# A change to a kernel

A Trainium2 kernel in raw Bass. Each change is traced through the code before it is run; then its result is given, and at the end why.

## The inputs

The reference program's inputs, by name, type and shape:

~~~text
x: float32 [32, 128, 1024]
ctx_4096: float32 [32, 128, 1024]
L0_xattn_Wq: float32 [64, 128]
L0_xattn_bq: float32 [64]
L0_xattn_Wk: float32 [64, 128]
L0_xattn_bk: float32 [64]
L0_xattn_Wv: float32 [128, 128]
L0_xattn_bv: float32 [128]
L0_ffn_weight: float32 [1024, 1024]
L0_ffn_bias: float32 [1024]
L0_ffn_gate_w: float32 [8, 1024]
L0_ffn_in_channel_scale: float32 [8, 1024]
L0_ffn_out_channel_scale: float32 [8, 1024]
L1_xattn_Wq: float32 [1024, 1024]
L1_xattn_bq: float32 [1024]
L1_xattn_Wk: float32 [1024, 1024]
L1_xattn_bk: float32 [1024]
L1_ffn_A: float32 [8, 16, 1024]
L1_ffn_B: float32 [8, 1024, 16]
L1_ffn_Wr: float32 [8, 1024]
L1_ffn_br: float32 [8]
~~~

## The kernel

This version passes the check below. Parts that the changes do not touch are left out, as marked.

~~~python
from contextlib import ExitStack
import concourse.bass as bass
from concourse import mybir
F32 = mybir.dt.float32
F32R = mybir.dt.float32r
ALU = mybir.AluOpType
ACT = mybir.ActivationFunctionType
AX_X = mybir.AxisListType.X
P = 128
HALF = 512
EPS = 1e-5
class Steps:
    def __init__(self, sem, per):
        self.sem, self.per = sem, per
    def begin(self, b):
        self.base, self.n = b * self.per, 0
# ... lines 17 to 20 left out
    def end(self):
        assert self.n == self.per, (self.n, self.per)
def build(nc, x, ctx_, wq0, bq0, wk0, bk0, wv0, bv0, w_ffn, b_ffn, gate, ics, ocs,
          wq1, bq1, wk1, bk1, a1, b1, wr1, br1, out):
    NB, S, D = x.shape
    DQK = wq0.shape[0]
# ... lines 27 to 29 left out
    T = D // P
# ... lines 31 to 34 left out
    with top:
# ... lines 36 to 39 left out
        ident = sb("ident", [P, P])
        ones = sb("ones", [P, T])
        minus_half = sb("minus_half", [P, 1])
        wqT = sb("wqT", [P, P])
        wkT = sb("wkT", [P, P])
        wvT = sb("wvT", [P, P])
        bq_col = sb("bq_col", [P, 1])
        bk_col = sb("bk_col", [P, 1])
# ... lines 48 to 51 left out
        ocs3 = sb("ocs3", [96, D], F32R)
# ... lines 53 to 60 left out
        with ExitStack() as tmp:
# ... lines 62 to 87 left out
            with nc.Block() as block:
                @block.sync
                def _(sp):
# ... lines 91 to 100 left out
                    ):
                        sp.dma_start(dst, src).then_inc(small_in, 16)
                        n_small += 1
                    assert n_small == 14
                    sp.dma_start(a_nat[:, :], a1.rearrange("h r d -> (h r) d")).then_inc(low_in, 16)
                    for h in range(E):
                        sp.dma_start(b_nat[:, :, h, :], b1[h].rearrange("(t p) r -> p t r", p=P)).then_inc(low_in, 16)
                    sp.wait_ge(zeroed, 2)
                    for k in range(3):
                        sp.dma_start(ics_f[32 * k:32 * k + E, :], ics).then_inc(scales_in, 16)
                        sp.dma_start(ocs_f[32 * k:32 * k + E, :], ocs).then_inc(scales_in, 16)
                    sp.dma_start(wf_nat[:, :, :], w_ffn.rearrange("(t p) h -> p t h", p=P)).then_inc(ffn_in, 16)
                @block.gpsimd
                def _(pool):
                    nc.gpsimd.memset(ident[:, :], 0.0).then_inc(ident_made, 1)
# ... lines 116 to 133 left out
                def _(dve):
# ... lines 135 to 138 left out
                    nc.vector.tensor_copy(ocs3[:, :], ocs_f[:, :]).then_inc(split, 1)
                    dve.wait_ge(split, 2)
                    for hi, full in ((ics3, query_bias), (ocs3, ocs_f)):
                        nc.vector.tensor_tensor(hi[64:96, :], full[64:96, :], hi[64:96, :].bitcast(F32), ALU.subtract).then_inc(split, 1)
# ... lines 143 to 171 left out
                def _(pe):
                    pe.wait_ge(ident_made, 2)
                    pe.wait_ge(small_in, 14 * 16)
                    for n, (kind, i) in enumerate(groups):
# ... lines 176 to 197 left out
                        elif kind == "sign":
                            if i == 0:
                                pe.wait_ge(ffn_in, 16)
                            for j in range(4):
                                to = 4 * (i % 2) + j
                                last = nc.tensor.transpose(s[:, j * P:(j + 1) * P],
                                                           wf_nat[:, to, (i // 2) * P:(i // 2 + 1) * P], ident[:, :])
                        elif kind == "m":
# ... lines 206 to 211 left out
                        elif kind == "rows":
                            for t in range(T):
                                last = nc.tensor.matmul(s[:, :], bq1_col[:, t:t + 1].to_broadcast([P, P]),
                                                        wk_nat[:, t, i * HALF:(i + 1) * HALF], start=t == 0, stop=t == T - 1)
                        else:
# ... lines 217 to 220 left out
                            for t in range(T):
                                last = nc.tensor.matmul(s[:, T:T + 1], bq1_col[:, t:t + 1].to_broadcast([P, P]),
                                                        bk1_col[:, t:t + 1], start=t == 0, stop=t == T - 1)
                        last.then_inc(filled, 1)
        c_in = sb("c_in", [P, D])
        xn = sb("xn", [P, D])
        v_hi = sb("v_hi", [P, T, P], F32R)
        v_lo = sb("v_lo", [P, T, P], F32R)
        q_hl = sb("q_hl", [P, D], F32R)
        q_hm = sb("q_hm", [DQK + 1, D], F32R)
        k_hh = sb("k_hh", [P, D], F32R)
        k_l1 = sb("k_l1", [DQK + 1, D], F32R)
        cT = sb("cT", [P, T, P])
        neg_max = sb("neg_max", [P, DQK + T])
# ... lines 235 to 237 left out
        p_sum = sb("p_sum", [P, D])
# ... lines 239 to 241 left out
        den_inv = sb("den_inv", [P, T])
        den_rows = sb("den_rows", [P, D])
        res = sb("res", [P, D])
        xn_c = sb("xn_c", [P, D])
        xnT = sb("xnT", [P, T, P])
        y_hi = sb("y_hi", [P, T, P], F32R)
        y_lo = sb("y_lo", [P, T, P], F32R)
# ... lines 249 to 265 left out
        route3T = sb("route3T", [96, P], F32R)
# ... lines 267 to 275 left out
        scores = [psum(f"scores{i}", [P, D]) for i in range(2)]
        acc = psum("acc", [P, D])
        shared = [psum(f"shared{i}", [P, HALF]) for i in range(2)]
        const_made = sem("const_made")
        c_loaded = sem("c_loaded")
        xn_loaded = sem("xn_loaded")
# ... lines 282 to 287 left out
        cT_done = sem("cT_done")
        q_done = sem("q_done")
        k_done = sem("k_done")
        v_done = sem("v_done")
        maxscores_done = sem("maxscores_done")
        kw_done = sem("kw_done")
# ... lines 294 to 296 left out
        den_done = sem("den_done")
        den_turned = sem("den_turned")
        kwT_done = sem("kwT_done")
        xnT_done = [None] + [sem(f"xnT_done{i}") for i in (1, 2, 3)]
        route_done = sem("route_done")
        routeT_done = sem("routeT_done")
        iscale_done = sem("iscale_done")
        oscale_done = sem("oscale_done")
        ffn_done = sem("ffn_done")
# ... lines 306 to 311 left out
        cT_a_ready = sem("cT_a_ready")
        cT_b_ready = sem("cT_b_ready")
        k_hi_ready = sem("k_hi_ready")
        q_hi_ready = sem("q_hi_ready")
        q_ready = sem("q_ready")
        k_ready = sem("k_ready")
        v_hi_ready = sem("v_hi_ready")
        v_ready = sem("v_ready")
        row_max = sem("row_max")
        kw_ready = sem("kw_ready")
        max_ready = sem("max_ready")
        exp_ready = sem("exp_ready")
        p_hi_ready = sem("p_hi_ready")
        p_lo_ready = sem("p_lo_ready")
        p_summed = sem("p_summed")
        den_inv_ready = sem("den_inv_ready")
        den_rows_ready = sem("den_rows_ready")
        x1_ready = sem("x1_ready")
# ... lines 330 to 338 left out
        y_ready = sem("y_ready")
        y_hi_ready = sem("y_hi_ready")
        y_lo_ready = sem("y_lo_ready")
# ... lines 342 to 350 left out
        lowT_ready = sem("lowT_ready")
        out_ready = sem("out_ready")
        dve_prepare = Steps(sem("dve_prepare"), 2)
# ... lines 354 to 357 left out
        def half(h):
            return slice(h * HALF, (h + 1) * HALF)
        def tile4(buf, h):
            return buf[:, 4 * h:4 * h + 4, :].rearrange("p t c -> p (t c)")
        def nth(per, b, n):
            if isinstance(b, int):
                return max(0, per * min(b, NB - 1) + n)
            return b * per + n
# ... lines 366 to 372 left out
        with nc.Block() as block:
            @block.sync
            def _(sp):
# ... lines 376 to 382 stand in the diff
                    if attend:
                        sp.wait_ge(normed[1], nth(1, a - 1, 1))
                        sp.wait_ge(biased, nth(1, a - 1, 1))
                        sp.dma_start(x1[:, :], x[a]).then_inc(x1_loaded, 16)
                    if chain:
                        sp.wait_ge(att_done, nth(2, c - 1, 2))
                        sp.dma_start(c_val[:, :], ctx_[c]).then_inc(val_loaded, 16)
                        sp.wait_ge(out_ready, nth(2, c, 2))
                        sp.dma_start(out[c], result[:, :]).then_inc(stored, 16)
                iterations(sp, body)
                sp.wait_ge(stored, 16 * NB)
            @block.gpsimd
            def _(pool):
                def norm_scale(i, b):
                    pool.wait_ge(var_ready[i], nth(1, b, 1))
                    pool.wait_ge(normed[i], nth(1, b - 1, 1))
                    pool_norm[i].begin(b)
                    pool_norm[i].chain(pool, nc.gpsimd.tensor_tensor(rstd[i][:, :], var_eps[i][:, :], minus_half[:, :], ALU.pow))
                    nc.gpsimd.tensor_tensor(shift[i][:, :], neg_mean[i][:, :], rstd[i][:, :], ALU.mult).then_inc(shift_ready[i], 1)
                    pool_norm[i].end()
                def body(k, prepare, attend, chain):
                    b, a, c = k, k - 1, k - 2
                    if chain:
                        pool.wait_ge(x1_ready, nth(2, c, 2))
                        pool.wait_ge(out_ready, nth(2, c - 1, 2))
                        nc.gpsimd.tensor_tensor(res[:, :], x1[:, :], bias_rows[:, :], ALU.add).then_inc(biased, 1)
                    if prepare:
                        norm_scale(0, b)
                    for s in range(T):
                        if attend and s >= 1:
                            pool.wait_ge(exp_ready, nth(8, a, s + 1))
                            if s == 1:
                                pool.wait_ge(den_done, nth(1, a - 1, 1))
                                nc.gpsimd.tensor_tensor(p_sum[:, :], prob[0][:, :], prob[1][:, :], ALU.add).then_inc(p_summed, 1)
                            else:
                                pool.wait_ge(p_summed, nth(7, a, s - 1))
                                nc.gpsimd.tensor_tensor(p_sum[:, :], p_sum[:, :], prob[s % 2][:, :], ALU.add).then_inc(p_summed, 1)
# ... lines 420 to 423 left out
                    if attend:
# ... lines 425 to 427 left out
            def _(act):
                def normalize(i, b, to, src):
                    act.wait_ge(shift_ready[i], nth(1, b, 1))
                    nc.scalar.activation(to[:, :], src[:, :], ACT.Identity, bias=shift[i][:, :],
                                         scale=rstd[i][:, :]).then_inc(normed[i], 1)
                def transposed_half(i, c):
                    act.wait_ge(xnT_done[i], nth(2, c, 1))
                    nc.scalar.activation(tile4(xnT, 0), shared[0][:, :], ACT.Identity).then_inc(xnT_a_ready[i], 1)
                def body(k, prepare, attend, chain):
                    b, a, c = k, k - 1, k - 2
                    if chain:
                        act.wait_ge(xnT_done[3], nth(2, c - 1, 2))
                        normalize(1, c, xn_c, x1)
                        act.wait_ge(low_done, nth(1, c - 1, 1))
                        transposed_half(1, c)
                    if attend:
                        act.wait_ge(kw_done, nth(2, a, 1))
                        act.wait_ge(kwT_done, nth(2, a - 1, 2))
                        nc.scalar.activation(kw[:, half(0)], acc[:, half(0)], ACT.Identity).then_inc(kw_ready, 1)
                    if prepare:
                        normalize(0, b, xn, xn)
                    if chain:
                        act.wait_ge(r_max_ready, nth(1, c, 1))
                        nc.scalar.activation(r_exp[0][:, :], shared[0][:, 0:E], ACT.Exp, bias=r_max[0][:, :],
                                             accum_out=r_sum[0][:, :]).then_inc(r_exp_ready, 1)
                        act.wait_ge(routeT_done, nth(1, c, 1))
                        act.wait_ge(oscale_done, nth(2, c - 1, 2))
                        nc.scalar.activation(route3T[:, :], shared[1][0:96, 0:P], ACT.Identity).then_inc(routeT_ready, 1)
                        for h in range(2):
                            act.wait_ge(y_ready, nth(2, c, h + 1))
                            act.wait_ge(ffn_done, nth(2, c - 1, 2))
                            nc.scalar.activation(tile4(y_hi, h), tile4(xnT, h), ACT.Identity).then_inc(y_hi_ready, 1)
                    if attend:
                        act.wait_ge(kw_done, nth(2, a, 2))
                        nc.scalar.activation(kw[:, half(1)], acc[:, half(1)], ACT.Identity).then_inc(kw_ready, 1)
                    if chain:
                        for h in range(2):
                            act.wait_ge(oscale_done, nth(2, c, h + 1))
                            act.wait_ge(x2_ready, nth(2, c - 1, 2))
                            nc.scalar.activation(oscale[:, half(h)], shared[h][:, :], ACT.Identity).then_inc(oscale_ready, 1)
                    if attend:
                        for h in range(2):
                            act.wait_ge(max_turned, nth(2, a, h + 1))
                            nc.scalar.activation(q_hm[DQK:DQK + 1, half(h)], scores[0][DQK:DQK + 1, half(h)],
                                                 ACT.Identity).then_inc(max_ready, 1)
                    for s in range(T):
                        if attend:
                            act.wait_ge(scores_done, nth(8, a, s + 1))
                            act.wait_ge(p_lo_ready, nth(8, a, s - 1))
                            act.wait_ge(p_summed, nth(7, a, (-1, 0, 1)[s] if s < 3 else s - 2))
                            nc.scalar.activation(prob[s % 2][:, :], scores[s % 2][:, :], ACT.Exp).then_inc(exp_ready, 1)
                        if chain and s == 3:
                            act.wait_ge(xnT_done[1], nth(2, c, 2))
                            normalize(2, c, xn_c, res)
                        if chain and s == 5:
                            act.wait_ge(y_lo_ready, nth(2, c, 2))
                            transposed_half(2, c)
                        if chain and s == 6:
                            act_chain.begin(c)
                            act.wait_ge(s_max_ready, nth(1, c, 1))
                            act_chain.chain(act, nc.scalar.activation(r_bias[:, :], r_max[1][:, :], ACT.Identity, scale=SCALE1))
                            act_chain.end()
                            act.wait_ge(attnT_done, nth(1, c - 1, 1))
                            nc.scalar.activation(attn[:, :], shared[0][:, 0:P], ACT.Exp, bias=r_bias[:, :], scale=SCALE1,
                                                 accum_out=r_sum[1][:, :]).then_inc(attn_ready, 1)
                        if chain and s == 7:
                            act.wait_ge(attnT_done, nth(1, c, 1))
                            act.wait_ge(att_done, nth(2, c - 1, 2))
                            nc.scalar.activation(attnT[:, :], shared[1][:, 0:P], ACT.Identity).then_inc(attnT_ready, 1)
                    if prepare:
                        for h in range(2):
                            act.wait_ge(q_done, nth(2, b, h + 1))
# ... lines 500 to 523 stand in the diff
                            act.wait_ge(pv_done, nth(8, b - 1, 8))
                            nc.scalar.activation(tile4(v_hi, h), scores[0][:, half(h)], ACT.Identity).then_inc(v_hi_ready, 1)
                    if chain:
# ... lines 527 to 537 stand in the diff
                nc.vector.memset(k_l1[DQK:DQK + 1, :].bitcast(F32), 1.0).then_inc(const_made, 1)
                nc.vector.memset(neg_max[:, :], 0.0).then_inc(const_made, 1)
                nc.vector.memset(route3[:, :].bitcast(F32), 0.0).then_inc(const_made, 1)
                dve.wait_ge(const_made, 3)
                def statistics(steps, i, b, src):
                    dve.wait_ge(shift_ready[i], nth(1, b - 1, 1))
                    nc.vector.bn_stats(stat[i][:, 0:6], src[:, half(0)])
                    steps.chain(dve, nc.vector.bn_stats(stat[i][:, 6:12], src[:, half(1)]))
                    nc.vector.memset(var_eps[i][:, :], EPS)
                    steps.chain(dve, nc.vector.bn_aggr(mean_var[i][:, :], stat[i][:, :]))
                    nc.vector.tensor_scalar(neg_mean[i][:, :], mean_var[i][:, 0:1], -1.0, None, ALU.mult)
                    nc.vector.tensor_tensor(var_eps[i][:, :], mean_var[i][:, 1:2], var_eps[i][:, :], ALU.add).then_inc(var_ready[i], 1)
                def row_maximum(a, t):
                    dve.wait_ge(maxscores_done, nth(8, a, t + 1))
                    dve.wait_ge(max_turned, nth(2, a - 1, 2))
                    nc.vector.tensor_reduce(neg_max[:, DQK + t:DQK + t + 1], scores[t % 2][:, :], AX_X, ALU.max,
                                            negate=True).then_inc(row_max, 1)
                def transposed_half(i, c):
                    dve.wait_ge(xnT_done[i], nth(2, c, 2))
                    nc.vector.tensor_copy(tile4(xnT, 1), shared[1][:, :]).then_inc(xnT_b_ready[i], 1)
                def half_of_x2(c, h):
                    dve.wait_ge(ffn_done, nth(2, c, h + 1))
                    dve.wait_ge(oscale_ready, nth(2, c, h + 1))
                    dve_chain.chain(dve, nc.vector.tensor_tensor(oscale[:, half(h)], shared[h][:, :], oscale[:, half(h)], ALU.mult))
                    nc.vector.tensor_tensor(res[:, half(h)], res[:, half(h)], oscale[:, half(h)], ALU.add).then_inc(x2_ready, 1)
                def body(k, prepare, attend, chain):
                    b, a, c = k, k - 1, k - 2
                    if chain:
                        dve_chain.begin(c)
                    if attend:
# ... lines 568 to 591 stand in the diff
                        dve_chain.chain(dve, nc.vector.tensor_scalar(route[:, :], r_exp[0][:, :], r_inv[0][:, :], None, ALU.mult))
                        dve.wait_ge(routeT_done, nth(1, c - 1, 1))
                        nc.vector.tensor_copy(route3[:, 0:E], route[:, :])
# ... lines 595 to 620 stand in the diff
                            dve.wait_ge(pv_done, nth(8, a, s - 1))
                            nc.vector.tensor_copy(p_hi[s % 2][:, :], prob[s % 2][:, :]).then_inc(p_hi_ready, 1)
# ... lines 623 to 631 stand in the diff
                            transposed_half(2, c)
                        if chain and s == 4:
                            dve.wait_ge(sc1_done, nth(1, c, 1))
                            nc.vector.tensor_reduce(r_max[1][:, :], shared[0][:, 0:P], AX_X, ALU.max,
                                                    negate=True).then_inc(s_max_ready, 1)
                        if chain and s == 6:
                            dve.wait_ge(attn_ready, nth(1, c, 1))
                            dve_chain.chain(dve, nc.vector.reciprocal(r_inv[1][:, :], r_sum[1][:, :]))
                    if chain:
                        for h in range(2):
                            dve.wait_ge(att_done, nth(2, c, h + 1))
                            nc.vector.scalar_tensor_tensor(res[:, half(h)], shared[h][:, :], r_inv[1][:, :], res[:, half(h)],
# ... lines 644 to 649 stand in the diff
                            dve.wait_ge(kwT_done, nth(2, a, h + 1))
                            nc.vector.tensor_tensor(kwT[:, 4 * h:4 * h + 4, :], shared[h][:, :].rearrange("p (t c) -> p t c", t=4),
                                                    key_bias[:, 4 * h:4 * h + 4].unsqueeze(2).to_broadcast([P, 4, P]),
# ... lines 653 to 682 stand in the diff
                        dve.wait_ge(lowT_done, nth(1, c - 1, 1))
# ... lines 684 to 694 stand in the diff
                        for h in range(2):
                            dve.wait_ge(den_rows_ready, nth(2, a, h + 1))
# ... lines 697 to 702 stand in the diff
                    if chain:
                        dve.wait_ge(stored, nth(16, c - 1, 16))
                        for h in range(2):
                            dve.wait_ge(out_done, nth(2, c, h + 1))
                            nc.vector.tensor_tensor(result[:, half(h)], shared[h][:, :], res[:, half(h)], ALU.add).then_inc(out_ready, 1)
                        dve_chain.end()
                iterations(dve, body)
            @block.tensor
            def _(pe):
                mm = nc.tensor.matmul
                pe.wait_ge(const_made, 3)
                def transposes(h, src, semaphore):
                    for j in range(4):
                        t = 4 * h + j
                        last = nc.tensor.transpose(shared[h][:, j * P:(j + 1) * P], src[:, t * P:(t + 1) * P], ident[:, :])
                    last.then_inc(semaphore, 1)
                def query_scores(a, t):
                    if t == 0:
# ... lines 721 to 727 stand in the diff
                    last.then_inc(maxscores_done, 1)
                def keys_through_queries(a, t):
                    h = t // 4
                    if t == 0:
                        pe.wait_ge(x1_ready, nth(2, a - 1, 2))
                        pe.wait_ge(cT_a_ready, nth(1, a, 1))
                        pe.wait_ge(cT_b_ready, nth(1, a, 1))
                    for f in (2 * (t % 4), 2 * (t % 4) + 1):
# ... lines 736 to 746 stand in the diff
                    elif s == 1:
                        pe.wait_ge(row_max, nth(8, a, 8))
                    else:
                        pe.wait_ge(exp_ready, nth(8, a, s - 1))
                    for h in range(2):
                        mm(scores[s % 2][:, half(h)], k_hh[:, s * P:(s + 1) * P], q_hl[:, half(h)], start=True, stop=False)
                        last = mm(scores[s % 2][:, half(h)], k_l1[:, s * P:(s + 1) * P], q_hm[:, half(h)], start=False, stop=True)
                    last.then_inc(scores_done, 1)
                def weigh_values(a, s):
                    if s == 0:
                        pe.wait_ge(kw_ready, nth(2, a, 2))
                        pe.wait_ge(v_ready, nth(2, a, 2))
                    pe.wait_ge(p_hi_ready, nth(8, a, s + 1))
                    pe.wait_ge(p_lo_ready, nth(8, a, s + 1))
                    for v, p, first, end in ((v_hi, p_hi, s == 0, False), (v_lo, p_hi, False, False), (v_hi, p_lo, False, s == T - 1)):
                        for h in range(2):
                            last = mm(acc[:, half(h)], v[:, s, :], p[s % 2][:, half(h)], start=first, stop=end)
                    last.then_inc(pv_done, 1)
                def body(k, prepare, attend, chain):
                    b, a, c = k, k - 1, k - 2
# ... lines 767 to 787 stand in the diff
                                for j in range(4):
                                    f = 4 * h + j
# ... lines 790 to 801 stand in the diff
                            for j in range(4):
                                t = 4 * h + j
                                last = nc.tensor.transpose(scores[0][0:DQK + 1, t * P:(t + 1) * P], neg_max[:, t:t + DQK + 1],
                                                           ident[:, :])
                            last.then_inc(max_turned, 1)
                    if chain:
# ... lines 808 to 820 stand in the diff
                        if chain and s == 3:
                            pe.wait_ge(normed[2], nth(1, c, 1))
                            for h in range(2):
                                transposes(h, xn_c, xnT_done[2])
                        if chain and s == 4:
# ... lines 826 to 829 left out
                            for f in range(T):
                                mm(shared[0][:, 0:P], xnT[:, f, :], kwT[:, f, :], start=f == 0, stop=False)
                            mm(shared[0][:, 0:P], key_col[:, :].to_broadcast([P, P]), ident[:, :], start=False,
                               stop=True).then_inc(sc1_done, 1)
                        if chain and s == 6:
                            pe.wait_ge(attn_ready, nth(1, c, 1))
                            nc.tensor.transpose(shared[1][:, 0:P], attn[:, :], ident[:, :]).then_inc(attnT_done, 1)
                        if prepare and s == 7:
                            pe.wait_ge(c_loaded, nth(16, b, 16))
                            pe.wait_ge(exp_ready, nth(8, a, 7))
                            for h in range(2):
                                mm(scores[0][:, half(h)], wqT[:, :], c_in[:, half(h)], start=True, stop=True).then_inc(q_done, 1)
                        if chain and s == 7:
                            pe.wait_ge(attnT_ready, nth(1, c, 1))
                            pe.wait_ge(val_loaded, nth(16, c, 16))
                            for h in range(2):
# ... lines 846 to 853 stand in the diff
                    if prepare:
# ... lines 855 to 869 stand in the diff
                        for f in range(T):
# ... lines 871 to 881 stand in the diff
                        for h in range(2):
                            for j in range(4):
                                t = 4 * h + j
                                last = mm(scores[0][:, t * P:(t + 1) * P], xn[:, t * P:(t + 1) * P], wvT[:, :], start=True, stop=True)
# ... lines 886 to 908 stand in the diff
        'L0_ffn_weight', 'L0_ffn_bias', 'L0_ffn_gate_w', 'L0_ffn_in_channel_scale', 'L0_ffn_out_channel_scale',
        'L1_xattn_Wq', 'L1_xattn_bq', 'L1_xattn_Wk', 'L1_xattn_bk', 'L1_ffn_A', 'L1_ffn_B', 'L1_ffn_Wr', 'L1_ffn_br']
# ... lines 911 to 924 left out
~~~

## The check

Each version is built for the chip and then run in the instruction-level simulator with its race detector on. The run must end, and the outputs must be finite and agree with the reference within bounds. A version can fail by a data race, a semaphore race, a deadlock, NaN or inf, wrong values, a read of memory that it has not written, or a refusal by the build. The simulator fills memory that was never written with NaN and refuses most reads of bytes that still belong to an earlier tile.

## Change 1, to the kernel above

~~~diff
--- before.py
+++ after.py
@@ -376,7 +376,7 @@
                 def body(k, prepare, attend, chain):
                     b, a, c = k, k - 1, k - 2
                     if prepare:
-                        sp.wait_ge(k_done, nth(2, b - 1, 2))
+                        sp.wait_ge(cT_done, nth(2, b - 1, 2))
                         sp.dma_start(c_in[:, :], ctx_[b]).then_inc(c_loaded, 16)
                         sp.wait_ge(v_done, nth(2, b - 1, 2))
                         sp.dma_start(xn[:, :], x[b]).then_inc(xn_loaded, 16)
@@ -500,24 +500,29 @@
                             nc.scalar.activation(q_hl[:, half(h)], scores[0][:, half(h)], ACT.Identity, bias=bq_col[:, :])
                             nc.scalar.activation(q_hm[0:DQK, half(h)], scores[0][0:DQK, half(h)], ACT.Identity,
                                                  bias=bq_col[0:DQK, :]).then_inc(q_hi_ready, 1)
+                    if prepare:
+                        for h in range(2):
+                            act.wait_ge(k_done, nth(2, b, h + 1))
+                            nc.scalar.activation(k_hh[:, half(h)], scores[1][:, half(h)], ACT.Identity,
+                                                 bias=bk_col[:, :]).then_inc(k_hi_ready, 1)
+                    if chain:
+                        act.wait_ge(xnT_done[2], nth(2, c, 2))
+                        normalize(3, c, xn_c, res)
+                    if prepare:
                         act.wait_ge(cT_done, nth(2, b, 1))
                         act.wait_ge(kw_done, nth(2, b - 1, 2))
                         nc.scalar.activation(tile4(cT, 0), shared[0][:, :], ACT.Identity).then_inc(cT_a_ready, 1)
                     if chain:
-                        act.wait_ge(xnT_done[2], nth(2, c, 2))
-                        normalize(3, c, xn_c, res)
-                    if prepare:
-                        for h in range(2):
-                            act.wait_ge(k_done, nth(2, b, h + 1))
-                            nc.scalar.activation(k_hh[:, half(h)], scores[1][:, half(h)], ACT.Identity,
-                                                 bias=bk_col[:, :]).then_inc(k_hi_ready, 1)
-                    if chain:
                         act.wait_ge(sc1_done, nth(1, c, 1))
                         transposed_half(3, c)
-                    if chain:
                         act.wait_ge(l_max_ready, nth(1, c, 1))
                         nc.scalar.activation(r_exp[1][:, :], logit[:, :], ACT.Exp, bias=r_max[2][:, :],
                                              accum_out=r_sum[2][:, :]).then_inc(l_exp_ready, 1)
+                    if attend:
+                        for h in range(2):
+                            act.wait_ge(den_turned, nth(2, a, h + 1))
+                            act.wait_ge(x1_ready, nth(2, a - 1, 2))
+                            nc.scalar.activation(den_rows[:, half(h)], scores[1][:, half(h)], ACT.Identity).then_inc(den_rows_ready, 1)
                     if prepare:
                         for h in range(2):
                             act.wait_ge(v_done, nth(2, b, h + 1))
@@ -527,11 +532,6 @@
                         act.wait_ge(lowT_done, nth(1, c, 1))
                         act.wait_ge(out_done, nth(2, c - 1, 2))
                         nc.scalar.activation(low_T[:, :], shared[1][:, 0:P], ACT.Identity).then_inc(lowT_ready, 1)
-                    if attend:
-                        for h in range(2):
-                            act.wait_ge(den_turned, nth(2, a, h + 1))
-                            act.wait_ge(x1_ready, nth(2, a - 1, 2))
-                            nc.scalar.activation(den_rows[:, half(h)], shared[h][:, :], ACT.Identity).then_inc(den_rows_ready, 1)
                 iterations(act, body)
             @block.vector
             def _(dve):
@@ -568,24 +568,18 @@
                         dve_attend.begin(a)
                         row_maximum(a, 0)
                         row_maximum(a, 1)
-                        row_maximum(a, 2)
                     if chain:
                         dve.wait_ge(low_done, nth(1, c - 1, 1))
                         transposed_half(1, c)
-                    if prepare:
-                        dve.wait_ge(xn_loaded, nth(16, b, 16))
-                        dve_prepare.begin(b)
-                        statistics(dve_prepare, 0, b, xn)
-                        dve_prepare.end()
-                    if attend:
+                    if attend:
+                        row_maximum(a, 2)
                         row_maximum(a, 3)
-                        row_maximum(a, 4)
                     if chain:
                         dve.wait_ge(route_done, nth(1, c, 1))
                         nc.vector.tensor_reduce(r_max[0][:, :], shared[0][:, 0:E], AX_X, ALU.max,
                                                 negate=True).then_inc(r_max_ready, 1)
                     if attend:
-                        row_maximum(a, 5)
+                        row_maximum(a, 4)
                     if chain:
                         dve.wait_ge(r_exp_ready, nth(1, c, 1))
                         dve_chain.chain(dve, nc.vector.reciprocal(r_inv[0][:, :], r_sum[0][:, :]))
@@ -595,26 +589,33 @@
                         dve_chain.chain(dve, nc.vector.tensor_copy(route3[:, 64:64 + E], route[:, :]))
                         nc.vector.tensor_tensor(route3[:, 32:32 + E], route[:, :], route3[:, 0:E].bitcast(F32),
                                                 ALU.subtract).then_inc(route_ready, 1)
+                    if prepare:
+                        dve.wait_ge(xn_loaded, nth(16, b, 16))
+                        dve_prepare.begin(b)
+                        statistics(dve_prepare, 0, b, xn)
+                        dve_prepare.end()
+                    if attend:
+                        row_maximum(a, 5)
+                        row_maximum(a, 6)
+                    if chain:
+                        for h in range(2):
+                            dve.wait_ge(iscale_done, nth(2, c, h + 1))
+                            nc.vector.tensor_tensor(tile4(xnT, h), tile4(xnT, h), shared[h][:, :], ALU.mult).then_inc(y_ready, 1)
+                    if attend:
+                        row_maximum(a, 7)
+                    if chain:
+                        for h in range(2):
+                            dve.wait_ge(y_hi_ready, nth(2, c, h + 1))
+                            dve.wait_ge(ffn_done, nth(2, c - 1, 2))
+                            nc.vector.tensor_tensor(tile4(y_lo, h), tile4(xnT, h), tile4(y_hi, h).bitcast(F32),
+                                                    ALU.subtract).then_inc(y_lo_ready, 1)
                         dve.wait_ge(val_loaded, nth(16, c, 16))
                         dve.wait_ge(sc1_done, nth(1, c - 1, 1))
                         dve_chain.chain(dve, nc.vector.tensor_tensor_reduce(
                             out=den_rows[:, :], in0=c_val[:, :], in1=query_bias[:, :], scale=1.0, scalar=0.0,
                             op0=ALU.mult, op1=ALU.add, accum_out=key_sum[:, :]))
                         nc.vector.tensor_tensor(key_col[:, :], key_sum[:, :], bqbk[:, :], ALU.add).then_inc(key_col_ready, 1)
-                    if attend:
-                        row_maximum(a, 6)
-                        row_maximum(a, 7)
-                    if chain:
-                        for h in range(2):
-                            dve.wait_ge(iscale_done, nth(2, c, h + 1))
-                            nc.vector.tensor_tensor(tile4(xnT, h), tile4(xnT, h), shared[h][:, :], ALU.mult).then_inc(y_ready, 1)
-                        for h in range(2):
-                            dve.wait_ge(y_hi_ready, nth(2, c, h + 1))
-                            dve.wait_ge(ffn_done, nth(2, c - 1, 2))
-                            nc.vector.tensor_tensor(tile4(y_lo, h), tile4(xnT, h), tile4(y_hi, h).bitcast(F32),
-                                                    ALU.subtract).then_inc(y_lo_ready, 1)
                         dve.wait_ge(biased, nth(1, c, 1))
-                        half_of_x2(c, 0)
                     for s in range(T):
                         if attend:
                             dve.wait_ge(exp_ready, nth(8, a, s + 1))
@@ -623,9 +624,9 @@
                             dve.wait_ge(p_hi_ready, nth(8, a, s + 1))
                             nc.vector.tensor_tensor(p_lo[s % 2][:, :], prob[s % 2][:, :], p_hi[s % 2][:, :].bitcast(F32),
                                                     ALU.subtract).then_inc(p_lo_ready, 1)
-                        if chain and s == 0:
+                        if chain and s == 1:
+                            half_of_x2(c, 0)
                             half_of_x2(c, 1)
-                        if chain and s == 1:
                             dve.wait_ge(x2_ready, nth(2, c, 2))
                             statistics(dve_chain, 2, c, res)
                         if chain and s == 3:
@@ -644,6 +645,12 @@
                                                            ALU.mult, ALU.add).then_inc(x3_ready, 1)
                         dve.wait_ge(x3_ready, nth(2, c, 2))
                         statistics(dve_chain, 3, c, res)
+                    if prepare:
+                        for h in range(2):
+                            dve.wait_ge(q_hi_ready, nth(2, b, h + 1))
+                            nc.vector.scalar_tensor_tensor(q_hl[DQK:P, half(h)], scores[0][DQK:P, half(h)], bq_col[DQK:P, :],
+                                                           q_hl[DQK:P, half(h)].bitcast(F32), ALU.add,
+                                                           ALU.subtract).then_inc(q_ready, 1)
                     if attend:
                         dve.wait_ge(sc1_done, nth(1, a - 1, 1))
                         for h in range(2):
@@ -653,30 +660,24 @@
                                                     ALU.add).then_inc(kwT_ready, 1)
                     if prepare:
                         for h in range(2):
-                            dve.wait_ge(q_hi_ready, nth(2, b, h + 1))
-                            nc.vector.scalar_tensor_tensor(q_hl[DQK:P, half(h)], scores[0][DQK:P, half(h)], bq_col[DQK:P, :],
-                                                           q_hl[DQK:P, half(h)].bitcast(F32), ALU.add,
-                                                           ALU.subtract).then_inc(q_ready, 1)
-                        dve.wait_ge(cT_done, nth(2, b, 2))
-                        dve.wait_ge(kw_done, nth(2, b - 1, 2))
-                        nc.vector.tensor_copy(tile4(cT, 1), shared[1][:, :]).then_inc(cT_b_ready, 1)
-                        for h in range(2):
                             dve.wait_ge(k_hi_ready, nth(2, b, h + 1))
                             nc.vector.scalar_tensor_tensor(k_l1[0:DQK, half(h)], scores[1][0:DQK, half(h)], bk_col[0:DQK, :],
                                                            k_hh[0:DQK, half(h)].bitcast(F32), ALU.add,
                                                            ALU.subtract).then_inc(k_ready, 1)
+                        dve.wait_ge(cT_done, nth(2, b, 2))
+                        dve.wait_ge(kw_done, nth(2, b - 1, 2))
+                        nc.vector.tensor_copy(tile4(cT, 1), shared[1][:, :]).then_inc(cT_b_ready, 1)
                     if chain:
                         transposed_half(3, c)
+                    if attend:
+                        dve.wait_ge(den_done, nth(1, a, 1))
+                        dve.wait_ge(den_turned, nth(2, a - 1, 2))
+                        nc.vector.reciprocal(den_inv[:, :], scores[1][:, 0:T * T].rearrange("p (t e) -> p t e", t=T)[:, :, 0]
+                                             ).then_inc(den_inv_ready, 1)
                     if chain:
                         dve.wait_ge(low_done, nth(1, c, 1))
                         dve_chain.chain(dve, nc.vector.tensor_tensor(logit[:, :], shared[0][:, HR:HR + E], br_rows[:, :], ALU.add))
                         nc.vector.tensor_reduce(r_max[2][:, :], logit[:, :], AX_X, ALU.max, negate=True).then_inc(l_max_ready, 1)
-                    if attend:
-                        dve.wait_ge(den_done, nth(1, a, 1))
-                        dve.wait_ge(den_turned, nth(2, a - 1, 2))
-                        nc.vector.reciprocal(den_inv[:, :], shared[1][:, 0:T * T].rearrange("p (t e) -> p t e", t=T)[:, :, 0]
-                                             ).then_inc(den_inv_ready, 1)
-                    if chain:
                         dve.wait_ge(l_exp_ready, nth(1, c, 1))
                         dve_chain.chain(dve, nc.vector.reciprocal(r_inv[2][:, :], r_sum[2][:, :]))
                         dve_chain.chain(dve, nc.vector.tensor_scalar(route1[:, :], r_exp[1][:, :], r_inv[2][:, :], LORA, ALU.mult, ALU.mult))
@@ -684,11 +685,6 @@
                         nc.vector.tensor_tensor(low[:, :].rearrange("p (h r) -> p h r", h=E),
                                                 shared[0][:, 0:HR].rearrange("p (h r) -> p h r", h=E),
                                                 route1[:, :].unsqueeze(2).to_broadcast([P, E, R]), ALU.mult).then_inc(low_ready, 1)
-                    if prepare:
-                        for h in range(2):
-                            dve.wait_ge(v_hi_ready, nth(2, b, h + 1))
-                            nc.vector.tensor_tensor(tile4(v_lo, h), scores[0][:, half(h)], tile4(v_hi, h).bitcast(F32),
-                                                    ALU.subtract).then_inc(v_ready, 1)
                     if attend:
                         dve.wait_ge(pv_done, nth(8, a, 8))
                         dve.wait_ge(x1_loaded, nth(16, a, 16))
@@ -697,6 +693,12 @@
                             dve_attend.chain(dve, nc.vector.tensor_tensor(den_rows[:, half(h)], acc[:, half(h)], den_rows[:, half(h)], ALU.mult))
                             nc.vector.scalar_tensor_tensor(x1[:, half(h)], den_rows[:, half(h)], bv_col[:, :], x1[:, half(h)],
                                                            ALU.add, ALU.add).then_inc(x1_ready, 1)
+                    if prepare:
+                        for h in range(2):
+                            dve.wait_ge(v_hi_ready, nth(2, b, h + 1))
+                            nc.vector.tensor_tensor(tile4(v_lo, h), scores[0][:, half(h)], tile4(v_hi, h).bitcast(F32),
+                                                    ALU.subtract).then_inc(v_ready, 1)
+                    if attend:
                         dve.wait_ge(x1_ready, nth(2, a, 2))
                         statistics(dve_attend, 1, a, x1)
                         dve_attend.end()
@@ -721,7 +723,9 @@
                         pe.wait_ge(q_ready, nth(2, a, 2))
                         pe.wait_ge(k_ready, nth(2, a, 2))
                         pe.wait_ge(v_ready, nth(2, a, 2))
-                    if t >= 2:
+                    elif t == 1:
+                        pe.wait_ge(den_rows_ready, nth(2, a - 1, 2))
+                    else:
                         pe.wait_ge(row_max, nth(8, a, t - 1))
                     for h in range(2):
                         last = mm(scores[t % 2][:, half(h)], q_hl[:, t * P:(t + 1) * P], k_hh[:, half(h)], start=True, stop=True)
@@ -736,11 +740,12 @@
                         last = mm(acc[:, half(h)], cT[:, f, :], mT[:, f, half(h)], start=f == 0, stop=f == T - 1)
                     if f == T - 1:
                         last.then_inc(kw_done, 1)
-                def feed_forward(h):
-                    for f in range(T):
+                def feed_forward(h, fs):
+                    for f in fs:
                         mm(shared[h][:, :], y_hi[:, f, :], signT[:, f, half(h)], start=f == 0, stop=False)
                         last = mm(shared[h][:, :], y_lo[:, f, :], signT[:, f, half(h)], start=False, stop=f == T - 1)
-                    last.then_inc(ffn_done, 1)
+                    if f == T - 1:
+                        last.then_inc(ffn_done, 1)
                 def key_scores(a, s):
                     if s == 0:
                         pe.wait_ge(max_ready, nth(2, a, 2))
@@ -767,21 +772,21 @@
                     for t in range(T):
                         if attend:
                             query_scores(a, t)
-                        if chain and t == 2:
+                        if chain and t == 1:
                             pe.wait_ge(normed[1], nth(1, c, 1))
                             for h in range(2):
                                 pe.wait_ge(out_ready, nth(2, c - 1, h + 1))
                                 transposes(h, xn_c, xnT_done[1])
-                        if chain and t == 4:
+                        if chain and t == 3:
                             pe.wait_ge(xnT_a_ready[1], nth(1, c, 1))
                             pe.wait_ge(xnT_b_ready[1], nth(1, c, 1))
                             for f in range(T):
                                 last = mm(shared[0][:, 0:E], xnT[:, f, :], gateT[:, f, 0:E], start=f == 0, stop=f == T - 1)
                             last.then_inc(route_done, 1)
-                        if chain and t == 6:
+                        if chain and t == 5:
                             pe.wait_ge(route_ready, nth(1, c, 1))
                             nc.tensor.transpose(shared[1][0:96, 0:P], route3[:, :].bitcast(F32), ident[:, :]).then_inc(routeT_done, 1)
-                        if chain and t == 7:
+                        if chain and t == 6:
                             pe.wait_ge(routeT_ready, nth(1, c, 1))
                             pe.wait_ge(r_exp_ready, nth(1, c, 1))
                             for h in range(2):
@@ -790,12 +795,12 @@
                                     last = mm(shared[h][:, j * P:(j + 1) * P], ics3[:, f * P:(f + 1) * P], route3T[:, :],
                                               start=True, stop=True)
                                 last.then_inc(iscale_done, 1)
+                        if chain and t == 7:
+                            for h in range(2):
+                                pe.wait_ge(y_ready, nth(2, c, h + 1))
+                                mm(shared[h][:, :], route3T[:, :], ocs3[:, half(h)], start=True, stop=True).then_inc(oscale_done, 1)
                         if attend:
                             keys_through_queries(a, t)
-                    if chain:
-                        for h in range(2):
-                            pe.wait_ge(y_ready, nth(2, c, h + 1))
-                            mm(shared[h][:, :], route3T[:, :], ocs3[:, half(h)], start=True, stop=True).then_inc(oscale_done, 1)
                     if attend:
                         pe.wait_ge(row_max, nth(8, a, 8))
                         for h in range(2):
@@ -808,13 +813,14 @@
                         pe.wait_ge(y_lo_ready, nth(2, c, 2))
                         pe.wait_ge(y_hi_ready, nth(2, c, 2))
                         pe.wait_ge(oscale_ready, nth(2, c, 1))
-                        feed_forward(0)
+                        feed_forward(0, range(0, 3))
                     if attend:
                         key_scores(a, 0)
                         key_scores(a, 1)
                     if chain:
+                        feed_forward(0, range(3, T))
                         pe.wait_ge(oscale_ready, nth(2, c, 2))
-                        feed_forward(1)
+                        feed_forward(1, range(T))
                     for s in range(T):
                         if attend and s + 2 < T:
                             key_scores(a, s + 2)
@@ -846,8 +852,11 @@
                                 mm(shared[h][:, :], attnT[:, :], c_val[:, half(h)], start=True, stop=True).then_inc(att_done, 1)
                         if attend:
                             weigh_values(a, s)
-                    if attend:
-                        pe.wait_ge(kw_ready, nth(2, a, 2))
+                    if prepare:
+                        pe.wait_ge(exp_ready, nth(8, a, 8))
+                        for h in range(2):
+                            mm(scores[1][:, half(h)], wkT[:, :], c_in[:, half(h)], start=True, stop=True).then_inc(k_done, 1)
+                    if attend:
                         for h in range(2):
                             pe.wait_ge(x3_ready, nth(2, c, h + 1))
                             transposes(h, kw, kwT_done)
@@ -855,15 +864,18 @@
                         for h in range(2):
                             pe.wait_ge(kwT_ready, nth(2, a, h + 1))
                             transposes(h, c_in, cT_done)
-                        pe.wait_ge(exp_ready, nth(8, a, 8))
-                        for h in range(2):
-                            mm(scores[1][:, half(h)], wkT[:, :], c_in[:, half(h)], start=True, stop=True).then_inc(k_done, 1)
                     if chain:
                         pe.wait_ge(normed[3], nth(1, c, 1))
                         for h in range(2):
                             pe.wait_ge(kwT_ready, nth(2, a, h + 1))
                             pe.wait_ge((cT_a_ready, cT_b_ready)[h], nth(1, b, 1))
                             transposes(h, xn_c, xnT_done[3])
+                    if attend:
+                        pe.wait_ge(p_summed, nth(7, a, 7))
+                        pe.wait_ge(k_ready, nth(2, b, 2))
+                        for t in range(T):
+                            last = mm(scores[1][:, t * T:(t + 1) * T], p_sum[:, t * P:(t + 1) * P], ones[:, :], start=True, stop=True)
+                        last.then_inc(den_done, 1)
                     if chain:
                         pe.wait_ge(xnT_a_ready[3], nth(1, c, 1))
                         pe.wait_ge(xnT_b_ready[3], nth(1, c, 1))
@@ -871,11 +883,13 @@
                             last = mm(shared[0][:, 0:HR + E], xnT[:, f, :], lowT[:, f, :], start=f == 0, stop=f == T - 1)
                         last.then_inc(low_done, 1)
                     if attend:
-                        pe.wait_ge(p_summed, nth(7, a, 7))
-                        pe.wait_ge(cT_b_ready, nth(1, b, 1))
-                        for t in range(T):
-                            last = mm(shared[1][:, t * T:(t + 1) * T], p_sum[:, t * P:(t + 1) * P], ones[:, :], start=True, stop=True)
-                        last.then_inc(den_done, 1)
+                        pe.wait_ge(den_inv_ready, nth(1, a, 1))
+                        for h in range(2):
+                            for j in range(4):
+                                t = 4 * h + j
+                                last = nc.tensor.transpose(scores[1][:, t * P:(t + 1) * P],
+                                                           den_inv[:, t:t + 1].to_broadcast([P, P]), ident[:, :])
+                            last.then_inc(den_turned, 1)
                     if prepare:
                         pe.wait_ge(normed[0], nth(1, b, 1))
                         pe.wait_ge(q_ready, nth(2, b, 2))
@@ -886,23 +900,9 @@
                             last.then_inc(v_done, 1)
                     if chain:
                         pe.wait_ge(low_ready, nth(1, c, 1))
-                        pe.wait_ge(den_inv_ready, nth(1, a, 1))
                         nc.tensor.transpose(shared[1][:, 0:P], low[:, :], ident[:, :]).then_inc(lowT_done, 1)
-                    if attend:
-                        pe.wait_ge(den_inv_ready, nth(1, a, 1))
-                        pe.wait_ge(cT_a_ready, nth(1, b, 1))
-                        for h in range(2):
-                            if h == 1:
-                                pe.wait_ge(lowT_ready, nth(1, c, 1))
-                            for j in range(4):
-                                t = 4 * h + j
-                                last = nc.tensor.transpose(shared[h][:, j * P:(j + 1) * P],
-                                                           den_inv[:, t:t + 1].to_broadcast([P, P]), ident[:, :])
-                            last.then_inc(den_turned, 1)
-                    if chain:
                         pe.wait_ge(lowT_ready, nth(1, c, 1))
                         for h in range(2):
-                            pe.wait_ge(den_rows_ready, nth(2, a, h + 1))
                             mm(shared[h][:, :], low_T[:, :], bT[:, half(h)], start=True, stop=True).then_inc(out_done, 1)
                 iterations(pe, body)
 _INS = ['x', 'ctx_4096', 'L0_xattn_Wq', 'L0_xattn_bq', 'L0_xattn_Wk', 'L0_xattn_bk', 'L0_xattn_Wv', 'L0_xattn_bv',
~~~

### Trace

1. The hunks, in order:
 - SP: the `c_in` reload waits `cT_done` instead of `k_done`.
 - ACT tail: `k_hh` and `normalize(3)` move before `cT_a`. `den_rows` moves before `v_hi` and reads `scores[1]` instead of `shared[h]`.
 - DVE head: `row_maximum` calls shift. `statistics(dve_prepare, 0, b, xn)` moves from before `route_done` to after `route_ready`. `key_col` moves later.
 - DVE s loop: both `half_of_x2` calls move to s == 1.
 - DVE tail: the `q_hl` remainder precedes `kwT`, `k_l1` precedes `cT_b`, `den_inv` reads `scores[1]` and precedes `logit`, and `v_lo` follows x1.
 - PE `query_scores`: t == 1 waits `den_rows_ready`. `feed_forward(h, fs)` is split.
 - PE t loop: chain work comes one t earlier, and `oscale` moves to t == 7.
 - PE tail: the k projection comes first, den goes to `scores[1]`, `den_turned` goes to `scores[1]` before the v projection, and out loses its `den_rows_ready` wait.

2. SP. In the new PE order, c_in is read by the q projection, the k projection and `transposes(h, c_in, cT_done)`, the last of them. The Trainium skill (TensorE: Matmul & The Clock Gate) says matmuls complete in program order, so `cT_done` at 2b covers all three reads. Closed.

3. Bank reuse of `scores[1]`.
 - The k projection waits `exp_ready` 8a+8, so the last exponent read is over.
 - den waits `k_ready` 2b+2, which follows DVE's read. DVE itself waits `k_hi_ready`, so ACT's read is over too.
 - With prepare false (b = NB), `nth` clamps to 2*NB. The exponent read is then covered by `p_summed` 7a+7, because Pool waits `exp_ready` 8a+8 before its last add.
 - `den_turned` waits `den_inv_ready`. ACT reads half 0 (one 2 KiB bank) while PE may write half 1 (the other bank).
 - The next `query_scores(a, 1)` waits `den_rows_ready` of a-1, count 2. No conflict.

4. `shared` banks. `out` overwrites `shared[0]` after `low_ready`, which follows DVE's last read of `shared[0]`. It overwrites `shared[1]` after `lowT_ready`. With den moved away, the dropped `den_rows_ready` wait protects nothing there. Closed by `pe.wait_ge(lowT_ready, nth(1, c, 1))`.

5. `feed_forward(0, range(0, 3))` then `range(3, T)`. start is true only at f = 0 and stop only at f = 7. Between the parts, `key_scores` writes `scores[0]` and `scores[1]`, which are different banks, so the group's bits survive. `ffn_done` rises once per h, since only the range that ends at 7 satisfies `if f == T - 1`. Closed.

6. DVE head, moved statistics. Can the engines still reach each other? Take k = 2 with prepare, attend and chain all true: b = 2, a = 1, c = 0.
 - ACT runs `normalize(1, c, xn_c, x1)`, `transposed_half(1, c)` and kw half 0. It then reaches `if prepare: normalize(0, b, xn, xn)`, whose first line is `act.wait_ge(shift_ready[i], nth(1, b, 1))`, so `shift_ready[0]` >= 3.
 - Only after that does ACT reach `act.wait_ge(r_max_ready, nth(1, c, 1))` and the exponent with `.then_inc(r_exp_ready, 1)`. No hunk touches this part of ACT.

7. Who raises `shift_ready[0]` to 3? Pool's `norm_scale(0, b)`, which first has `pool.wait_ge(var_ready[i], nth(1, b, 1))`, so `var_ready[0]` >= 3. Earlier iterations k = 0 and 1 gave one each, leaving 2. The third increment is the last line of `statistics(dve_prepare, 0, b, xn)` on DVE at k = 2.

8. Where is DVE at k = 2? Its new order is: rows 0 and 1, `transposed_half(1, c)`, rows 2 and 3, `r_max` (`r_max_ready` = 1), row 4, then `dve.wait_ge(r_exp_ready, nth(1, c, 1))`, so `r_exp_ready` >= 1. The statistics of xn now come after `route_ready`, further down the same instruction stream.
 - The value is 0: no chain ran at k = 0 or 1, and ACT's only increment for c = 0 stands behind `normalize(0, b)`.
 - The cycle is DVE (`r_exp_ready`) -> ACT (`shift_ready[0]`) -> Pool (`var_ready[0]`) -> DVE.
 - Each wait stands in its own engine's stream before the increment the next one needs, so timing cannot break it.

9. Did the order before the change have this cycle? There DVE ran `statistics(dve_prepare, 0, b, xn)` before `route_done` and before `r_exp_ready`, so Pool and ACT could go on. The cycle is new.

10. Does an iteration with prepare and chain together exist? `iterations` is left out. `nth` has a branch for a b that is not an int, `return b * per + n`, without clamping. That fits a steady loop in which b = k, a = k-1 and c = k-2 are all valid, which needs NB >= 3.

11. Does anything stop the run earlier?
 - k = 0: ACT passes `normalize(0, 0)` after DVE's statistics, with no chain wait ahead of them.
 - k = 1: DVE takes rows 0 to 4, then the statistics. Rows need only PE scores. PE's `query_scores` at t >= 2 needs `row_max` t-1, and `keys_through_queries` needs `cT_a_ready`, already given. ACT's kw half 0 needs `kw_done` 1, reached at t = 3. All advance.
 - Tail: DVE `den_inv` waits `den_done`. PE gives it after `k_ready`, which DVE issues earlier, and after the xnT3 transposes, whose `normed[3]` comes before ACT's cT_a copy. ACT `den_rows` waits `den_turned`, which follows `den_inv_ready`. No cycle.

12. Weighing. The bank moves in steps 3 to 5 hold. The one fault is the three-engine cycle of steps 6 to 8. It is met at the first iteration that prepares and chains together, and it holds on every schedule. The forecast is that the run stops with ACT, Pool and DVE waiting on each other.

Verdict before the run: it deadlocks (chance of passing: 3 in 100).

### Result

The version deadlocked.

~~~text
DeadlockException: Deadlock detected!
simulate(): machine quiescent with 24 timeline(s) still parked — deadlock:
  Core 0: PL waits for DVE, DVE waits for ACT, ACT waits for PL.
  The program has branches, so an instruction said to be still to come may never run.
  Core 0: PL is stuck at I-685 (EventSemaphore, just before kernel.py:400): var_ready0 (Sem117) is 2 and must be >= 3. DVE I-1598 (TensorTensor, kern
~~~

## Trying a fix

Steps 6 to 8 found it: Pool stops with `var_ready0` at 2, needing 3. The message is cut at DVE's next TensorTensor; its cycle matches. ACT's `normalize(0, b, xn, xn)` must follow the exponent and `route3T` copy; moving it keeps the later statistics.

~~~diff
--- before.py
+++ after.py
@@ -445,6 +445,4 @@
                         act.wait_ge(kwT_done, nth(2, a - 1, 2))
                         nc.scalar.activation(kw[:, half(0)], acc[:, half(0)], ACT.Identity).then_inc(kw_ready, 1)
-                    if prepare:
-                        normalize(0, b, xn, xn)
                     if chain:
                         act.wait_ge(r_max_ready, nth(1, c, 1))
@@ -454,4 +452,7 @@
                         act.wait_ge(oscale_done, nth(2, c - 1, 2))
                         nc.scalar.activation(route3T[:, :], shared[1][0:96, 0:P], ACT.Identity).then_inc(routeT_ready, 1)
+                    if prepare:
+                        normalize(0, b, xn, xn)
+                    if chain:
                         for h in range(2):
                             act.wait_ge(y_ready, nth(2, c, h + 1))
~~~

ACT now raises `r_exp_ready` before it waits for `shift_ready[0]`. DVE can reach `route_ready` and the statistics, while PE's route transpose needs only four row maxima. Pool then frees ACT before `y_hi`. `normed[0]` is still raised once per batch, well before the v projection. The main risk is a race or deadlock in the reordered tail that the first stop hid; the printed waits there appear to close. Chance of passing: 85 in 100.

The patched version passed the check.

The pass confirms that moving one ACT call breaks the cycle, and `statistics(dve_prepare, 0, b, xn)` stays late. The patched version was not run on a chip. Two statements need correcting. The call need not follow the `route3T` copy; directly after the exponent would do. The route transpose waits for more than four maxima: `route_ready` follows `row_maximum(a, 4)`, the fifth. ACT gives up normalizing `xn` ahead of the exponent.

## Why change 1 failed

The deciding rule comes from the code: each engine runs its stream in order, so an increment that stands behind a blocked wait cannot help to free it. Before the change, DVE's early statistics let Pool and then ACT go on without `r_exp_ready`.

A chip would hang too, since the order is in the instruction streams. The Trainium skill (Debugging Trainium Hangs) lists unsatisfiable semaphore waits as a cause; not run on a chip.

The trace in hindsight. The forecast was right, and steps 6 to 8 decided it. Step 10 leaned on the left-out `iterations`. The message settles that doubt, since a need for a third increment means that b = 2 was to be prepared. The early part of step 11 is borne out as well, since iterations 0 and 1 gave their increments. The deadlock did not test the bank and accumulation arguments of steps 4 and 5. The patched version keeps those lines and passed, which agrees with them in the simulator only, and no run tested one of those hunks alone.

To carry over. When a block that feeds another engine is moved behind a wait in a hand-synchronised kernel, follow the moved block's increment through each consumer's stream, and check that none of them must pass it before giving the increment that the new wait needs. Do this for every combination of active pipeline stages that the loop runs; here the cycle needs an iteration that both prepares and chains.
